# A change to a kernel

A Trainium2 kernel in raw Bass. Each change is traced through the code before it is run; then its result is given, and at the end why.

## The inputs

From the reference program:

~~~python
kernel_name = 'mk_adaln_ffn_d4_seqx_r4_4dc4d3'
~~~

The reference program's inputs, by name, type and shape:

~~~text
x: float32 [32, 64, 1024]
cond_512: float32 [32, 128]
L0_cond_weights: float32 [4, 64, 64, 3]
L0_cond_biases: float32 [4, 64]
L0_cond_mod_w: float32 [4, 64, 128]
L0_cond_mod_b: float32 [4, 64]
L0_ffn_weight: float32 [1024, 1024]
L0_ffn_bias: float32 [1024]
L1_cond_weights: float32 [4, 64, 64, 3]
L1_cond_biases: float32 [4, 64]
L1_cond_mod_w: float32 [4, 64, 128]
L1_cond_mod_b: float32 [4, 64]
L1_ffn_base_w: float32 [1024, 1024]
L1_ffn_base_b: float32 [1024]
L1_ffn_A: float32 [64, 1024]
L1_ffn_B: float32 [16, 1024, 64]
L1_ffn_router_w: float32 [16, 1024]
L2_cond_weights: float32 [4, 64, 64, 3]
L2_cond_biases: float32 [4, 64]
L2_cond_mod_w: float32 [4, 64, 128]
L2_cond_mod_b: float32 [4, 64]
L2_ffn_W_base: float32 [1024, 1024]
L2_ffn_b_base: float32 [1024]
L2_ffn_W_router: float32 [8, 1024]
L2_ffn_b_router: float32 [8]
L2_ffn_lora_A: float32 [8, 1024, 16]
L2_ffn_lora_B: float32 [8, 16, 1024]
L3_cond_weights: float32 [4, 64, 64, 3]
L3_cond_biases: float32 [4, 64]
L3_cond_mod_w: float32 [4, 64, 128]
L3_cond_mod_b: float32 [4, 64]
L3_ffn_U1: float32 [1024, 256]
L3_ffn_V1: float32 [256, 5504]
L3_ffn_U2: float32 [2752, 256]
L3_ffn_V2: float32 [256, 1024]
L3_ffn_b1: float32 [5504]
L3_ffn_b2: float32 [1024]
~~~

## The kernel

This version passes the check below. Parts that the changes do not touch are left out, as marked.

~~~python
import itertools
from contextlib import ExitStack
import numpy as np
import concourse.bass as bass
from concourse import mybir
F32 = mybir.dt.float32
F32R = mybir.dt.float32r
BF16 = mybir.dt.bfloat16
I32 = mybir.dt.int32
U32 = mybir.dt.uint32
ALU = mybir.AluOpType
ACT = mybir.ActivationFunctionType
# ... lines 13 to 16 left out
P = 128
B = 32
C = 64
L = 1024
NP = B // 2
KB = L // P
HALF = 512
# ... lines 24 to 29 left out
R1, E1 = 64, 16
R2, E2 = 16, 8
RANK, INTER = 256, 2752
NIB = (INTER + P - 1) // P
LAST_I = INTER - (NIB - 1) * P
SMALL = {1: R1 + E1, 2: E2 + E2 * R2}
PASSES = ((0, 0), (0, 1), (1, 0))
# ... lines 37 to 42 stand in the diff
        eng.wait_ge(sem, value)
class Steps:
    def __init__(self, sem):
        self.sem, self.n = sem, 0
    def __call__(self, eng, ins):
        self.n += 1
        ins.then_inc(self.sem, 1)
# ... lines 50 to 52 left out
def outer(t, n):
    return t.unsqueeze(2).broadcast_to([t.shape[0], t.shape[1], n])
# ... lines 55 to 58 left out
def in_planes(t):
    return t.rearrange("p (s m) -> p s m", s=2)
# ... lines 61 to 70 left out
def take_edges(g, XE, p, row, one):
    planes = in_planes(row)
# ... lines 73 to 106 left out
def program(nc, d, xs):
    with ExitStack() as root:
        sems = {}
        def sem(name):
            if name not in sems:
                sems[name] = root.enter_context(nc.semaphore(name))
            return sems[name]
        steps = {n: Steps(sem("steps_" + n)) for n in ("dve", "pool")}
        ps = root.enter_context(nc.psum_tensor("ps", [P, 8, HALF], F32))
# ... lines 116 to 118 left out
        for layer in range(DEPTH):
            with ExitStack() as keep:
                kept = {}
                def keep_sb(name, shape, dt):
                    kept[name] = keep.enter_context(nc.sbuf_tensor(f"{name}_{layer}", shape, dt))
                if layer == 0:
                    keep_sb("H_all", [P, NP, L], F32)
                    keep_sb("wq", [P, KB, L], BF16)
                    keep_sb("hmax", [P, NP], F32)
                    keep_sb("w_inv", [P, 1], F32)
                    keep_sb("xin", [P, 2, L], F32)
                    keep_sb("bias", [P, L], F32)
                    keep_sb("xb", [P, L], F32)
                    prepare(nc, d, xs[0], packs, K, kept, sem, steps, ps)
                if layer == 1:
# ... lines 134 to 139 stand in the diff
                    keep_sb("v1", [P, 2, 2, 2, P], F32)
                    keep_sb("v1_hi", [P, 2, 2, 2, P], F32R)
                    keep_sb("v1_lo", [P, 2, 2, 2, P], F32R)
                    keep_sb("u2", [P, 2, RANK], F32)
                    keep_sb("u2_hi", [P, 2, RANK], F32R)
                    keep_sb("u2_lo", [P, 2, RANK], F32R)
                    keep_sb("b1", [P, 2, 2 * NIB], F32)
                    keep_sb("v2", [P, 2, L], F32)
                    keep_sb("v2_hi", [P, 2, L], F32R)
                    keep_sb("v2_lo", [P, 2, L], F32R)
# ... lines 150 to 164 left out
        def sb(name, shape, dt=F32):
            return ctx.enter_context(nc.sbuf_tensor("p_" + name, shape, dt))
# ... lines 167 to 222 left out
            sp.dma_start(kept["bias"][:, :], d["ffn0_bias"].partition_broadcast(P)).then_inc(sem("l0_bias_loaded"), 16)
# ... lines 224 to 416 left out
def conv_phase(nc, layer, d, x_src, x_dst, pack, K, kept, sem, steps, ps):
    g0 = NP * layer
    n = layer + 1
    r0 = g0 - NP
    lay = f"l{layer}_"
    with_ffn = layer in (1, 2)
    with ExitStack() as ctx:
        def sb(name, shape, dt=F32):
            return ctx.enter_context(nc.sbuf_tensor(lay + name, shape, dt))
        def sb2(name, shape):
            return [sb(name + "_hi", shape, F32R), sb(name + "_lo", shape, F32R)]
# ... lines 428 to 431 left out
        EY = sb("EY", [P, 3, 2, B])
        Xs = sb2("x", [P, 2, HALF + 2])
        Us = sb2("u", [P, 2, HALF + 4])
        Zs = sb2("z", [P, 2, TAPS, C])
        As = [sb("a_hi", [P, 2, 6 * C], F32R), sb("a_lo", [P, 2, 4 * C], F32R)]
        Gs = sb2("g", [P, 2, HALF])
        g_f = sb("g_f", [P, 2, HALF])
        if layer == 0:
            xin, xb = kept["xin"], kept["xb"]
            xb_loaded, xb_ready, xb_stored = sem("l0_xb_loaded"), sem("l0_xb_ready"), sem("l0_xb_stored")
            stage = sb("stage", [P, HALF])
            wamax = sb("wamax", [P, KB])
            wr = sb("wr", [P, 1])
            qv = sb("qv", [P, HALF])
            qm = sb("qm", [P, HALF])
# ... lines 447 to 472 stand in the diff
            logit = sb("logit", [P, E2])
            cum = [sb(f"cum{i}", [P, 4 + E2]) for i in range(4)]
            sup = sb("sup", [P, E2])
            tau = sb("tau", [P, 4])
            gate = sb("gate", [P, E2])
            hg = sb("hg", [P, E2, R2])
            gsp = sb2("gt", [P, P])
            bsp = sb2("b", [P, L])
        with ExitStack() as early:
            def sb_early(name, shape, dt=F32):
                return early.enter_context(nc.sbuf_tensor(lay + name, shape, dt))
# ... lines 484 to 494 left out
        hs = sb("hs", [P, 2, HALF])
        if layer > 0:
            hsp = sb2("h", [P, KB, P])
            VEs = [t[:, :, :].rearrange("p k m -> p (k m)")[:, 0:B * 27] for t in hsp]
        else:
            VEs = [t[:, :] for t in sb2("ve", [P, B * 27])]
        if with_ffn:
            xr = sb("xr", [P, L])
        chunks = []
        if with_ffn:
            w_dram = d["ffn1_w" if layer == 1 else "ffn2_w"].rearrange("(k p) o -> k p o", p=P)
# ... lines 506 to 512 stand in the diff
            u_dram = d["ffn3_u1"].rearrange("(a k p) o -> a p k o", p=P, a=2)
            for a in range(2):
                chunks.append((u_dram[a], [t[:, a * 4:a * 4 + 4, :] for t in u1sp], 4 * RANK))
        counts = (0, KB + 1, KB + 2, 2)
        ch0 = sum(counts[:layer])
# ... lines 518 to 523 left out
        def staged(k):
            src, dst, width = chunks[k]
# ... lines 526 to 531 left out
        def wait_lo(eng, k):
            if k < POOL_CHUNKS:
                eng.wait_ge(lo_by_pool, pool0 + k + 1)
            else:
                eng.wait_ge(lo_by_dve, ch0 - pool0 + k - POOL_CHUNKS + 1)
# ... lines 537 to 554 left out
        side = [sem(f"side{i}" if layer else f"l0_side{i}") if layer or i != 1 else None for i in range(5)]
        side0 = [NP * k for k in ((0, 0, 0, 0), (0, 0, 0, 0), (1, 1, 0, 0), (2, 2, 1, 1))[layer]]
        if layer == 0:
            half_loaded, xe_loaded = sem(lay + "half_loaded"), sem(lay + "xe_loaded")
        else:
            chunk_hi = sem("chunk_hi")
# ... lines 561 to 570 stand in the diff
        @block.sync
        def _(sp):
            def load_next(p, free):
                sp.wait_ge(xl_ready, free)
                (load_planes if layer else load_rows)(sp, xin, x_loaded, x_src, p)
            def load_unbiased(p):
                sp.wait_ge(xb_stored, 16 * p)
                sp.dma_start(xb[:, :], x_src[bass.ds(p * P, P), :]).then_inc(xb_loaded, 16)
            def store_biased(p):
                sp.wait_ge(xb_ready, p + 1)
                sp.dma_start(x_dst[bass.ds(p * P, P), :], xb[:, :]).then_inc(xb_stored, 16)
            def load_chunk(k):
                if k >= SLOTS:
                    wait_lo(sp, k - SLOTS)
                sp.dma_start(staged(k), chunks[k][0]).then_inc(chunk_loaded[k % SLOTS], 16)
            def load_pack():
                sp.dma_start(c_raw[:, :], pack).then_inc(c_loaded, 16)
            def load_residual(p):
                sp.dma_start(xr[:, :], x_src[bass.ds(p * P, P), :]).then_inc(xr_loaded, 16)
            def store(p):
                sp.wait_ge(xo_ready, r0 + p + 1)
                sp.dma_start(x_dst[bass.ds(p * P, P), :], xr[:, :]).then_inc(x_stored, 16)
# ... lines 593 to 599 stand in the diff
            for k in range(min(2, len(chunks))):
                load_chunk(k)
            if layer == 0:
                def load_blocks(a, b):
                    for k in range(a, b):
                        if k >= AHEAD_W:
                            sp.wait_ge(side[0], k - AHEAD_W + 1)
# ... lines 607 to 610 left out
                load_blocks(AHEAD_W, KB)
# ... lines 612 to 623 left out
            def iteration(p, first, ahead):
                if layer == 0:
                    if not first:
                        sp.wait_ge(side[2], p)
                    sp.dma_start(stage[:, :],
                                 d["ffn0_w_halves"][bass.ds(p * P, P), :]).then_inc(half_loaded, 16)
# ... lines 630 to 637 left out
                if with_ffn and not first:
                    sp.wait_ge(x_stored, 16 * (r0 + p))
# ... lines 640 to 661 left out
            if with_ffn:
                store(NP - 1)
                sp.wait_ge(x_stored, 16 * (r0 + NP))
        @block.tensor
        def _(pe):
            def edges_u():
                pe.wait_ge(xe_ready, n)
                k = 0
                for t in range(TAPS):
                    for ws, ms in PASSES:
                        mm = nc.tensor.matmul(
# ... lines 673 to 678 left out
            def edges_p():
                pe.wait_ge(ue_ready, n)
                pe.wait_ge(g_summed, g0 + 1)
                for h in range(2):
                    rows = slice(h * C, h * C + C)
                    k = 0
                    for t in range(TAPS):
                        for ws, ms in PASSES:
                            mm = nc.tensor.matmul(
# ... lines 688 to 692 left out
            def edges_v():
                pe.wait_ge(pe_ready, n)
                for h in range(2):
                    k = 0
                    for t in range(2):
                        for ws, ms in PASSES:
                            mm = nc.tensor.matmul(
# ... lines 700 to 705 left out
            def edges_y():
                pe.wait_ge(ve_ready, n)
                k = 0
                for t in range(4):
                    for ws, ms in PASSES:
                        moving = VEs[ms].rearrange("p (b s k) -> p s k b", s=3, k=9)[:, :, t:t + 3:2, :]
                        mm = nc.tensor.matmul(
# ... lines 713 to 720 left out
            def conv0_half(p, h):
# ... lines 722 to 724 left out
                for t in range(2):
                    for ws, ms in PASSES:
                        mm = nc.tensor.matmul(ps[:, h, :], c_part[ws][:, B0 + t * P:B0 + (t + 1) * P],
                                              Xs[ms][:, h, t:t + HALF], start=(k == 0), stop=(k == 5))
                        k += 1
                mm.then_inc(c0_done, 1)
            def weights_a(p):
# ... lines 732 to 734 left out
                for t in range(2):
                    for ws, ms in PASSES:
                        mm = nc.tensor.matmul(
# ... lines 738 to 741 left out
                mm.then_inc(a_done, 1)
            def weights_g(p):
                pe.wait_ge(al_ready, 2 * (g0 + p) + 2)
                if with_ffn and not (isinstance(p, int) and p < 2):
                    pe.wait_ge(xo_ready, r0 + p - 1)
                for h in range(2):
                    k = 0
                    for ws, ms in PASSES:
                        for b in (0, 2):
# ... lines 751 to 757 left out
                            mm = nc.tensor.matmul(out, weights, moving, start=(k == 0), stop=(k == 5),
                                                  skip_group_check=True)
                            k += 1
                    mm.then_inc(g_done, 1)
# ... lines 762 to 764 left out
            def main_half(p, h):
# ... lines 766 to 772 left out
                for q in range(-1, 3):
                    at = (4 - 2 * q) * C
                    for ws, ms in PASSES:
                        mm = nc.tensor.matmul(ps[:, 3 + h, :], Gs[ws][:, h, at:at + P],
                                              Us[ms][:, h, 1 + q:1 + q + HALF], start=(k == 0), stop=(k == 11))
                        k += 1
                mm.then_inc(m_done, 1)
            def transpose_h(p):
                for h in range(2):
                    pe.wait_ge(hs_patched, 2 * (g0 + p) + h + 1)
                    for k in range(4):
                        mm = nc.tensor.transpose(ps[:, 3 + h, k * P:(k + 1) * P],
                                                 hs[:, h, k * P:(k + 1) * P], ident[:, :])
                mm.then_inc(t_done, 1)
            def ffn(p, ahead):
                pe.wait_ge(hl_ready, g0 + p + 1)
                if with_ffn and ahead:
                    pe.wait_ge(g_summed, g0 + p + 2)
                first = isinstance(p, int) and p == 0
                if with_ffn and not first:
                    pe.wait_ge(small_read, r0 + p)
                if layer == 3 and not first:
                    pe.wait_ge(side[3], side0[3] + p)
# ... lines 796 to 801 stand in the diff
                    if layer == 3:
                        for ws, ms in PASSES:
                            mm = nc.tensor.matmul(ps[:, 7, 0:RANK], hsp[ws][:, b, :], u1sp[ms][:, b, :],
# ... lines 805 to 811 stand in the diff
                mm.then_inc(small_done, 1)
                if layer == 3:
                    return
                if not first:
                    pe.wait_ge(xo_ready, r0 + p)
                k = 0
                for b in range(KB):
                    if first:
                        wait_lo(pe, b + 1)
                    if layer == 2 and b == 6:
                        pe.wait_ge(side[0], side0[0] + p + 1)
                        nc.tensor.transpose(ps[:, 7, 3 * P:4 * P], hg[:, :, :].rearrange("p e r -> p (e r)"),
                                            ident[:, :]).then_inc(side[1], 1)
                    for ws, ms in PASSES:
# ... lines 826 to 832 stand in the diff
                        wait_lo(pe, KB + 1)
                    pe.wait_ge(side[3], side0[3] + p + 1)
                    for k, (ws, ms) in enumerate(PASSES):
                        for o in range(2):
                            mm = nc.tensor.matmul(ps[:, 5 + o, :], gsp[ws][:, :],
                                                  bsp[ms][:, o * HALF:(o + 1) * HALF],
                                                  start=False, stop=(k == 2))
                mm.then_inc(ffn_done, 1)
            def transpose_p(p):
                pe.wait_ge(side[0], side0[0] + p + 1)
                for r in range(2):
                    mm = nc.tensor.transpose(ps[:, 7, (2 + r) * P:(3 + r) * P], pr[:, r * P:(r + 1) * P], ident[:, :])
                mm.then_inc(side[1], 1)
# ... lines 846 to 852 left out
            def iteration(p, first, ahead):
                if first:
# ... lines 855 to 865 left out
                    else:
                        pe.wait_ge(side[4], 1)
                        nc.tensor.transpose(ps[:, 7, 0:P], qm[:, 0:1].broadcast_to([P, P]),
                                            ident[:, :]).then_inc(side[4], 1)
# ... lines 870 to 889 left out
        def _(act):
# ... lines 891 to 912 left out
            def cross_g(p):
                act.wait_ge(g_done, 2 * (g0 + p) + 2)
                wait_pos(act, gl_ready, g0 + p)
                nc.scalar.activation(g_f[0:C, :, C:HALF], ps[C:P, 5:7, 0:TAPS7], ACT.Copy).then_inc(g_crossed, 1)
                nc.scalar.activation(g_f[C:P, :, 0:TAPS7], ps[0:C, 5:7, C:HALF], ACT.Copy).then_inc(g_crossed, 1)
# ... lines 918 to 920 left out
            def read_h(p, h):
# ... lines 922 to 924 left out
                nc.scalar.activation(hs[:, h, :], ps[:, 3 + h, :], ACT.Identity,
                                     bias=EY[:, 1, 0, bass.ds(h * NP + p, 1)],
                                     scale=dem3e[:, bass.ds(h * NP + p, 1)]).then_inc(hs_ready, 1)
            def split_h(p):
                act.wait_ge(t_done, g0 + p + 1)
                if layer > 0:
                    dst = hsp[0][:, :, :]
                else:
                    dst = kept["H_all"][:, bass.ds(p, 1), :].rearrange("p a (k t) -> p (a k) t", k=KB)
                nc.scalar.activation(dst.rearrange("p k (h c) -> p h k c", h=2),
                                     ps[:, 3:5, :].rearrange("p h (k c) -> p h k c", c=C),
                                     ACT.Copy).then_inc(hh_ready, 1)
            def chunk(k):
# ... lines 938 to 947 stand in the diff
                if layer == 3:
                    act.wait_ge(small_done, r0 + p + 1)
                    nc.scalar.activation(pr[:, :], ps[:, 7, 0:RANK], ACT.Copy).then_inc(side[0], 1)
            def tail_p(p):
                act.wait_ge(side[1], side0[1] + p + 1)
                nc.scalar.activation(kept["pt_hi"][:, :, bass.ds(p * P, P)],
                                     ps[:, 7, 2 * P:4 * P].rearrange("p (r t) -> p r t", r=2),
                                     ACT.Copy).then_inc(side[2], 1)
            def next_weights():
                act.wait_ge(c_loaded, 16 * (layer + 1))
                act.wait_ge(c0_done, 2 * (g0 + NP))
                nc.scalar.activation(c_part[0][:, :], c_raw[:, :], ACT.Copy).then_inc(chi_ready, 1)
            todo = iter(range(len(chunks)))
# ... lines 961 to 974 left out
            def quantise(i):
                act.wait_ge(half_loaded, 16 * (i + 1))
                act.wait_ge(side[3], i + 1)
                nc.scalar.activation(qv[:, :], stage[:, :], ACT.Copy, scale=wr[:, :]).then_inc(side[2], 1)
# ... lines 979 to 1046 left out
        def _(dve):
# ... lines 1048 to 1150 left out
            def wmax(k):
                dve.wait_ge(block_loaded[k % AHEAD_W], 16 * (k // AHEAD_W + 1))
                v.tensor_reduce(wamax[:, k:k + 1], whole_block(k), AX_X, ALU.max,
                                apply_absolute_value=True).then_inc(side[0], 1)
# ... lines 1155 to 1170 left out
            split_g(0)
            some_maxima(1)
            def tail(p):
                def link(j, ins):
                    ins.then_inc(chain, 1)
                    dve.wait_ge(chain, chain_len * p + j + 1)
# ... lines 1177 to 1208 stand in the diff
                    link(0, v.tensor_copy(small[:, :], ps[:, 7, 0:SMALL[2]]))
                    link(1, v.tensor_tensor(small[:, :], small[:, :],
                                            ps[:, 7, SMALL[2]:2 * SMALL[2]], ALU.add))
                    link(2, v.tensor_tensor(logit[:, :], small[:, 0:E2], router_bias[:, :], ALU.add))
                    carry(0)
                    link(3, v.max(cum[0][:, w], logit[:, :]))
                    for j in range(3):
                        s = 1 << j
                        link(4 + j, v.tensor_tensor(cum[j + 1][:, w], cum[j][:, w],
                                                    cum[j][:, 4 - s:4 - s + E2], ALU.add))
                    link(7, v.tensor_tensor(sup[:, :], cum[0][:, w], rank[:, :], ALU.mult))
                    link(8, v.scalar_tensor_tensor(sup[:, :], sup[:, :], 1.0, cum[3][:, w],
                                                   ALU.add, ALU.is_gt))
                    link(9, v.tensor_reduce(tau[:, 0:1], sup[:, :], AX_X, ALU.add))
                    link(10, v.scalar_tensor_tensor(sup[:, :], rank[:, :], tau[:, 0:1], cum[3][:, w],
# ... lines 1224 to 1229 left out
                    v.tensor_tensor(hg[:, :, :],
                                    small[:, E2:E2 + E2 * R2].rearrange("p (e r) -> p e r", e=E2),
                                    outer(gate[:, :], R2), ALU.mult).then_inc(side[0], 1)
                    dve.wait_ge(side[2], side0[2] + p + 1)
                    v.tensor_tensor(gsp[1][:, :], ps[:, 7, 3 * P:4 * P], gsp[0][:, :].bitcast(F32),
                                    ALU.subtract).then_inc(side[3], 1)
                    dve.wait_ge(side[3], side0[3] + p + 1)
                    v.tensor_copy(tau[:, 0:1], tau[:, 0:1]).then_inc(small_read, 1)
                if with_ffn:
                    dve.wait_ge(ffn_done, r0 + p + 1)
                    dve.wait_ge(xr_biased, r0 + p + 1)
                    x2 = xr[:, :].rearrange("p (s c m) -> p s c m", s=2, c=2)
                    v.tensor_tensor(x2, ps[:, 5:7, :].rearrange("p c (m s) -> p s c m", s=2), x2, ALU.add).then_inc(xo_ready, 1)
            def tail_p(p):
                dve.wait_ge(side[2], side0[2] + p + 1)
                cols = bass.ds(p * P, P)
                v.tensor_tensor(kept["pt_lo"][:, :, cols],
                                ps[:, 7, 2 * P:4 * P].rearrange("p (r t) -> p r t", r=2),
                                kept["pt_hi"][:, :, cols].bitcast(F32), ALU.subtract).then_inc(side[3], 1)
# ... lines 1249 to 1251 left out
            if layer in (1, 2):
                dve.wait_ge(side[4], 8 * layer * (layer + 1))
            def quantise(i):
                dve.wait_ge(side[2], i + 1)
                v.tensor_scalar(qm[:, :].bitcast(I32), qv[:, :].bitcast(I32), 0x7F800000, None,
                                ALU.bitwise_and).then_inc(chain, 1)
                dve.wait_ge(chain, 3 * i + 1)
                v.tensor_scalar(qm[:, :], qm[:, :], 2.0 ** -6, 1.5 * 2 ** 20, ALU.max,
                                ALU.mult).then_inc(chain, 1)
                dve.wait_ge(chain, 3 * i + 2)
                v.tensor_tensor(qv[:, :], qv[:, :], qm[:, :], ALU.add).then_inc(chain, 1)
                dve.wait_ge(chain, 3 * i + 3)
                dst = kept["wq"][:, :, :].rearrange("p k (o m) -> p (k o) m", o=2)[:, bass.ds(i, 1), :]
                v.tensor_tensor(dst.rearrange("p a m -> p (a m)"), qv[:, :], qm[:, :],
                                ALU.subtract).then_inc(side[3], 1)
            def first_pair():
# ... lines 1268 to 1279 left out
                if layer == 0:
                    dve.wait_ge(side[0], KB)
                    v.tensor_reduce(qm[:, 0:1], wamax[:, :], AX_X, ALU.max).then_inc(side[4], 1)
# ... lines 1283 to 1340 left out
        def _(pool):
# ... lines 1342 to 1361 left out
            def biased(p):
                pool.wait_ge(xb_loaded, 16 * (p + 1))
                g.tensor_tensor(xb[:, :], xb[:, :], kept["bias"][:, :], ALU.add).then_inc(xb_ready, 1)
# ... lines 1365 to 1376 left out
            def patch(p):
                for h in range(2):
                    pool.wait_ge(hs_ready, 2 * (g0 + p) + h + 1)
                    carry_over(g, hs[:, h, :].rearrange("p (a b) -> p a b", b=2)[:, 0:HALF // 2:HALF // 2 - 1, :],
                               EY[:, 0:3:2, :, bass.ds(h * NP + p, 1)].rearrange("p s m a -> p s (m a)"),
                               ones[:, :]).then_inc(hs_patched, 1)
            def iteration(p, first, ahead):
                patch(p)
                if layer == 0:
                    biased(p)
                if with_ffn:
                    pool.wait_ge(xr_loaded, 16 * (r0 + p + 1))
                    g.tensor_tensor(xr[:, :], xr[:, :], bias[:, :], ALU.add).then_inc(xr_biased, 1)
                if layer == 2:
# ... lines 1391 to 1396 stand in the diff
        def sb(name, shape, dt=F32):
            return ctx.enter_context(nc.sbuf_tensor("q_" + name, shape, dt))
        amax = sb("amax", [P, 2])
        inv = sb("inv", [P, 3])
        value = sb("value", [P, 2, L])
        magic = sb("magic", [P, 2, L])
        quant = sb("quant", [P, 2, KB, P], BF16)
        xr = sb("xr", [P, 2, L])
# ... lines 1405 to 1407 left out
        (amax_part, amax_all, inv_ready, value_ready, mask_ready, magic_ready, sum_ready,
         quant_ready, mm_done, xo_ready) = (sem(s) for s in names)
# ... lines 1410 to 1420 left out
        def _(sp):
            def load(p, s):
                sp.dma_start(xr[:, s, :], x_dst[bass.ds(p * P, P), :]).then_inc(xr_loaded[s], 16)
            def store(p, s):
                sp.wait_ge(xo_ready, p + 1)
                sp.dma_start(x_dst[bass.ds(p * P, P), :], xo[:, s, :]).then_inc(stored[s], 16)
# ... lines 1427 to 1439 left out
        def _(pool):
            with pool.Fori(0, NP // 2) as j:
                for s in range(2):
                    pool.wait_ge(xo_ready, 2 * j + s + 1)
# ... lines 1444 to 1501 left out
        def _(pe):
# ... lines 1503 to 1505 left out
            def body(p, s, first):
# ... lines 1507 to 1509 left out
                for k in range(KB):
                    for o in range(2):
                        mm = nc.tensor.matmul(ps[:, 2 * s + o, :], quant[:, s, k, :],
# ... lines 1513 to 1516 left out
def expert_delta(nc, d, x_src, x_dst, K, kept, sem, steps, ps):
    comb, res = kept["comb"], kept["res"]
    with ExitStack() as ctx:
        def sb(name, shape, dt=F32):
            return ctx.enter_context(nc.sbuf_tensor("e_" + name, shape, dt))
# ... lines 1522 to 1526 left out
        xr = sb("xr", [P, 2, L])
        xo = sb("xo", [P, 2, L])
        b_dram = d["ffn1_b"].rearrange("(k p) o -> k p o", p=P)
        (b_hi, b_lo, g_ready, t_done, gh_ready, gl_ready, mm_done, xo_ready, edges_taken) = (
            sem("e_" + s) for s in ("b_hi", "b_lo", "g_ready", "t_done", "gh_ready", "gl_ready",
                                    "mm_done", "xo_ready", "edges_taken"))
# ... lines 1533 to 1538 left out
        def _(sp):
            def load(p, s):
                sp.dma_start(xr[:, s, :], x_src[bass.ds(p * P, P), :]).then_inc(xr_loaded[s], 16)
            def store(p, s):
                sp.wait_ge(xo_ready, p + 1)
                sp.dma_start(x_dst[bass.ds(p * P, P), :], xo[:, s, :]).then_inc(stored[s], 16)
# ... lines 1545 to 1559 left out
        def _(pe):
# ... lines 1561 to 1569 left out
            def product(p, s, first):
                pe.wait_ge(gl_ready, p + 1)
                if not first:
                    pe.wait_ge(xo_ready, p - 1)
                n = 0
                for k in range(KB):
                    if isinstance(p, int) and p == 0:
                        pe.wait_ge(b_lo, k + 1)
                    for ws, ms in PASSES:
                        for o in range(2):
                            mm = nc.tensor.matmul(ps[:, 2 + 2 * s + o, :], gsp[ws][:, s, k, :],
# ... lines 1581 to 1583 left out
                mm.then_inc(mm_done, 1)
# ... lines 1585 to 1598 left out
        def _(act):
# ... lines 1600 to 1605 left out
            def split_b(k):
                nc.scalar.activation(bsp[0][:, k, :], raw(k), ACT.Copy).then_inc(b_hi, 1)
            act.wait_ge(sem("e_b_ahead"), 16 * AHEAD)
            split_b(0)
            hi(0, 0, True)
            for k in range(1, KB):
# ... lines 1612 to 1617 stand in the diff
                hi(2 * j + 1, 1, False)
        @block.vector
        def _(dve):
            v = nc.vector
            def build(p, s, first):
                if not first:
                    dve.wait_ge(t_done, p - 1)
                v.tensor_tensor(G[:, s, :, :],
                                comb[:, bass.ds(p, 1), :].rearrange("p a e -> p e a").broadcast_to([P, E1, R1]),
                                res[:, bass.ds(p, 1), :].broadcast_to([P, E1, R1]), ALU.mult).then_inc(g_ready, 1)
# ... lines 1628 to 1631 left out
            def finish(p, s, first):
# ... lines 1633 to 1637 left out
                v.tensor_tensor(xo[:, s, :].rearrange("p (t c m) -> p t c m", t=2, c=2),
                                ps[:, 2 + 2 * s:4 + 2 * s, :].rearrange("p c (m t) -> p t c m", t=2),
                                xr[:, s, :].rearrange("p (t c m) -> p t c m", t=2, c=2),
                                ALU.add).then_inc(xo_ready, 1)
            build(0, 0, True)
            build(1, 1, True)
            lo(0, 0)
            for k in range(KB):
# ... lines 1646 to 1651 stand in the diff
            finish(0, 0, True)
            build(3, 1, False)
            def turn(j, first):
                lo(2 * j + 1, 1)
                finish(2 * j - 1, 1, first)
                build(2 * j + 2, 0, False)
# ... lines 1658 to 1668 left out
        def _(pool):
            with pool.Fori(0, NP // 2) as j:
                for s in range(2):
                    pool.wait_ge(xo_ready, 2 * j + s + 1)
# ... lines 1673 to 1675 left out
def load_gated(sp, d, kept, loaded, i, s, m):
    v1_dram = d["ffn3_v1"].rearrange("(r p) (g i) -> p r g i", p=P, g=2)
    for r in range(2):
        sp.dma_start(kept["v1"][:, s, r, :, 0:m], v1_dram[:, r, :, bass.ds(i * P, m)]).then_inc(loaded, 16)
    sp.dma_start(kept["u2"][0:m, s, :], d["ffn3_u2"][bass.ds(i * P, m), :]).then_inc(loaded, 16)
def gated_ffn(nc, d, x_src, x_dst, kept, sem, steps, ps):
    pt = [kept["pt_hi"], kept["pt_lo"]]
    T = B * C // 2
    NT = T // P
    with ExitStack() as ctx:
        def sb(name, shape, dt=F32):
            return ctx.enter_context(nc.sbuf_tensor("f_" + name, shape, dt))
# ... lines 1688 to 1690 left out
        bias = sb("bias", [P, L])
# ... lines 1692 to 1695 left out
        xr = sb("xr", [P, NT, L])
# ... lines 1697 to 1719 left out
        def _(sp):
            sp.dma_start(bias_n[:, :], d["ffn3_bias"].partition_broadcast(P)).then_inc(bias_loaded, 16)
# ... lines 1722 to 1742 left out
        def _(pe):
            for half in range(2):
                def gate_up(n, s, g, short):
# ... lines 1746 to 1751 left out
                    for gu in range(2):
                        k = 0
                        for r in range(2):
                            for ws, ms in PASSES:
                                mm = nc.tensor.matmul(ps[0:m, 2 * g + gu, :], v1sp[ws][:, s, r, gu, 0:m],
# ... lines 1757 to 1759 left out
                def project(i, n, s, g, short):
# ... lines 1761 to 1767 left out
                    for r in range(2):
                        for k, (ws, ms) in enumerate(PASSES):
                            mm = nc.tensor.matmul(ps[:, 4 + 2 * g + r, :],
# ... lines 1771 to 1785 left out
                for t in range(NT):
# ... lines 1787 to 1790 left out
                    for r in range(2):
                        for ws, ms in PASSES:
                            for o in range(2):
                                mm = nc.tensor.matmul(ps[:, 4 + 2 * s + o, :], zsp[ws][:, r, t * P:(t + 1) * P],
# ... lines 1795 to 1799 left out
        def _(act):
# ... lines 1801 to 1813 left out
            def silu(i, n, g, m):
                act.wait_ge(gu_done, 2 * n + g + 1)
                nc.scalar.activation(gate[0:m, g, :], ps[0:m, 2 * g, :], ACT.Silu,
                                     bias=b1[0:m, 0, bass.ds(2 * i + g, 1)]).then_inc(silu_ready, 1)
# ... lines 1818 to 1952 left out
def kernel(**inputs):
# ... lines 1954 to 1962 left out
    for i in range(n_buf - 1):
        xs.append(nc.dram_tensor(f"x_{i + 1}", (B * C, L), F32, kind="Internal").ap())
    xs.append(nc.dram_tensor("out", (B * C, L), F32, kind="ExternalOutput").ap())
# ... lines 1966 to 1968 left out
~~~

## The check

Each version is built for the chip and then run in the instruction-level simulator with its race detector on. The run must end, and the outputs must be finite and agree with the reference within bounds. A version can fail by a data race, a semaphore race, a deadlock, NaN or inf, wrong values, a read of memory that it has not written, or a refusal by the build. The simulator fills memory that was never written with NaN and refuses most reads of bytes that still belong to an earlier tile.

## Change 1, to the kernel above

~~~diff
--- before.py
+++ after.py
@@ -37,6 +37,9 @@
 B0, C1, CU, C3, C4, UT, CT = 0, 2 * P, 5 * P, 8 * P, 10 * P, 14 * P, 17 * P
 CW = 19 * P
 TAPS7 = 7 * C
+THIRD = (L + R1 + E1) // 3
+REST = L - 2 * THIRD
+ROUTE_LINKS = 13
 XW, UW, PW = 10, 8, 6
 def wait_pos(eng, sem, value):
     if not isinstance(value, int) or value > 0:
@@ -134,6 +137,11 @@
                     keep_sb("comb", [P, NP, E1], F32)
                     keep_sb("res", [P, NP, R1], F32)
                     keep_sb("b_raw", [P, AHEAD, L], F32)
+                    keep_sb("small", [P, SMALL[1]], F32)
+                    for name, width in (("iota", E1), ("top", 8), ("nmax", 1), ("ex", E1), ("esum", 1), ("prob", E1),
+                                        ("indexf", 2), ("den", 2), ("pick", 2), ("carrier", 3)):
+                        keep_sb(name, [P, width], F32)
+                    keep_sb("index", [P, 8], U32)
                 if layer == 3:
                     keep_sb("pt_hi", [P, 2, B * C], F32R)
                     keep_sb("pt_lo", [P, 2, B * C], F32R)
@@ -447,26 +455,19 @@
         else:
             stage = kept["b_raw"] if layer == 1 else sb("stage", [P, SLOTS, KB * SMALL[2] if layer == 2 else L])
         if with_ffn:
-            carrier = sb("carrier", [P, 3])
             bias = sb("bias", [P, L])
-            wsp = sb2("w", [P, KB, L])
-            both_m = sb("m", [P, KB, 2 * SMALL[layer]], F32R)
-            msp = [both_m[:, :, i * SMALL[layer]:(i + 1) * SMALL[layer]] for i in range(2)]
-            small = sb("small", [P, SMALL[layer]])
+            if layer == 1:
+                wsp = sb2("w", [P, KB, 3 * THIRD])
+                msp = [t[:, :, L:3 * THIRD] for t in wsp]
+            else:
+                carrier = sb("carrier", [P, 3])
+                wsp = sb2("w", [P, KB, L])
+                both_m = sb("m", [P, KB, 2 * SMALL[2]], F32R)
+                msp = [both_m[:, :, i * SMALL[2]:(i + 1) * SMALL[2]] for i in range(2)]
+                small = sb("small", [P, SMALL[2]])
         if layer == 3:
             u1sp = sb2("u1", [P, KB, RANK])
             pr = sb("pr", [P, RANK])
-        if layer == 1:
-            iota = sb("iota", [P, E1])
-            top = sb("top", [P, 8])
-            nmax = sb("nmax", [P, 1])
-            ex = sb("ex", [P, E1])
-            esum = sb("esum", [P, 1])
-            prob = sb("prob", [P, E1])
-            index = sb("index", [P, 8], U32)
-            indexf = sb("indexf", [P, 2])
-            den = sb("den", [P, 2])
-            pick = sb("pick", [P, 2])
         if layer == 2:
             rank = sb("rank", [P, E2])
             router_bias = sb("router_bias", [P, E2])
@@ -506,7 +507,7 @@
             m_dram = d["ffn1_m" if layer == 1 else "ffn2_m"].rearrange("(k p) o -> p k o", p=P)
             chunks.append((m_dram, msp, KB * SMALL[layer]))
             for k in range(KB):
-                chunks.append((w_dram[k], [t[:, k, :] for t in wsp], L))
+                chunks.append((w_dram[k], [t[:, k, 0:L] for t in wsp], L))
         if layer == 2:
             chunks.append((d["ffn2_b"], [t[:, :] for t in bsp], L))
         if layer == 3:
@@ -561,10 +562,12 @@
             lo_by_pool, lo_by_dve = sem("lo_by_pool"), sem("lo_by_dve")
             small_done = sem("small_done")
         if layer < 3:
-            chain, chain_len = sem(lay + "chain"), 13 + layer
+            chain, chain_len = sem(lay + "chain"), 15
         if with_ffn:
             bias_loaded, small_read, ffn_done, xr_loaded, xr_biased, xo_ready, x_stored = (sem(s) for s in (
                 "bias_loaded", "small_read", "ffn_done", "xr_loaded", "xr_biased", "xo_ready", "x_stored"))
+        if layer == 1:
+            x_part = chain
         if layer == 2:
             xe_taken = sem(lay + "xe_taken")
         block = ctx.enter_context(nc.Block())
@@ -593,7 +596,7 @@
             if with_ffn:
                 sp.dma_start(bias_n[:, :], d[f"ffn{layer}_bias"].partition_broadcast(P)).then_inc(bias_loaded, 16)
             if layer == 1:
-                sp.dma_start(iota[:, :], d["count16"].partition_broadcast(P)).then_inc(side[4], 16)
+                sp.dma_start(kept["iota"][:, :], d["count16"].partition_broadcast(P)).then_inc(side[4], 16)
             if layer == 2:
                 sp.dma_start(rank[:, :], d["count8"].partition_broadcast(P)).then_inc(side[4], 16)
                 sp.dma_start(router_bias[:, :], d["ffn2_router_bias"].partition_broadcast(P)).then_inc(side[4], 16)
@@ -796,6 +799,20 @@
                 k = 0
                 if first and layer < 3:
                     wait_lo(pe, 0)
+                if layer == 1:
+                    if not first:
+                        pe.wait_ge(xo_ready, r0 + p)
+                    for b in range(KB):
+                        if first:
+                            wait_lo(pe, b + 1)
+                        for ws, ms in PASSES:
+                            for o in range(3):
+                                mm = nc.tensor.matmul(ps[:, 5 + o, 0:THIRD], hsp[ws][:, b, :],
+                                                      wsp[ms][:, b, o * THIRD:(o + 1) * THIRD],
+                                                      start=(k == 0), stop=(k == 3 * KB - 1))
+                            k += 1
+                    mm.then_inc(ffn_done, 1)
+                    return
                 for b in range(KB):
                     if first and layer == 3 and b % 4 == 0:
                         wait_lo(pe, b // 4)
@@ -805,7 +822,7 @@
                                                   start=(k == 0), stop=(k == 3 * KB - 1))
                             k += 1
                     else:
-                        for ws, m in ((0, 2 * SMALL[layer]), (1, SMALL[layer])):
+                        for ws, m in ((0, 2 * SMALL[2]), (1, SMALL[2])):
                             mm = nc.tensor.matmul(ps[:, 7, 0:m], hsp[ws][:, b, :], both_m[:, b, 0:m],
                                                   start=(k == 0), stop=(k == 2 * KB - 1), skip_group_check=True)
                             k += 1
@@ -826,7 +843,7 @@
                         for o in range(2):
                             mm = nc.tensor.matmul(ps[:, 5 + o, :], hsp[ws][:, b, :],
                                                   wsp[ms][:, b, o * HALF:(o + 1) * HALF],
-                                                  start=(k == 0), stop=(layer == 1 and k == 3 * KB - 1))
+                                                  start=(k == 0), stop=False)
                         k += 1
                 if layer == 2:
                     if first:
@@ -938,10 +955,8 @@
                 act.wait_ge(chunk_loaded[k % SLOTS], 16 * loads_of(k))
                 nc.scalar.activation(chunks[k][1][0], staged(k), ACT.Copy).then_inc(chunk_hi, 1)
             def tail(p):
-                if layer == 1:
-                    act.wait_ge(side[0], side0[0] + p + 1)
-                    nc.scalar.activation(ex[:, :], small[:, R1:R1 + E1], ACT.Exp, bias=nmax[:, :],
-                                         accum_out=esum[:, :]).then_inc(side[1], 1)
+                if layer == 1 and not (isinstance(p, int) and p == 0):
+                    route_exp(nc, act, kept, p - 1, sem)
                 if layer == 2:
                     act.wait_ge(side[1], side0[1] + p + 1)
                     nc.scalar.activation(gsp[0][:, :], ps[:, 7, 3 * P:4 * P], ACT.Copy).then_inc(side[2], 1)
@@ -1177,32 +1192,21 @@
                 def carry(j):
                     v.memset(carrier[:, j:j + 1], 0.0)
                 if layer == 1:
-                    dve.wait_ge(small_done, r0 + p + 1)
-                    link(0, v.tensor_copy(small[:, :], ps[:, 7, 0:SMALL[1]]))
-                    link(1, v.tensor_tensor(small[:, :], small[:, :],
-                                            ps[:, 7, SMALL[1]:2 * SMALL[1]], ALU.add))
-                    carry(0)
-                    link(2, v.max(top[:, :], small[:, R1:R1 + E1]))
-                    v.tensor_copy(kept["res"][:, bass.ds(p, 1), :], small[:, 0:R1].unsqueeze(1))
-                    v.tensor_scalar(nmax[:, :], top[:, 0:1], -1.0, None, ALU.mult).then_inc(side[0], 1)
-                    dve.wait_ge(side[1], side0[1] + p + 1)
-                    link(3, v.reciprocal(den[:, 0:1], esum[:, :]))
-                    link(4, v.tensor_scalar(prob[:, :], ex[:, :], den[:, 0:1], None, ALU.mult))
-                    carry(1)
-                    link(5, v.max(top[:, :], prob[:, :]))
-                    carry(2)
-                    link(6, v.max_index(index[:, :], top[:, :], prob[:, :]))
-                    link(7, v.tensor_copy(indexf[:, :], index[:, 0:2]))
-                    link(8, v.tensor_tensor(den[:, 1:2], top[:, 0:1], top[:, 1:2], ALU.add))
-                    link(9, v.tensor_scalar(den[:, 1:2], den[:, 1:2], 1e-6, None, ALU.add))
-                    link(10, v.reciprocal(den[:, 1:2], den[:, 1:2]))
-                    link(11, v.tensor_scalar(pick[:, :], top[:, 0:2], den[:, 1:2], 0.5, ALU.mult, ALU.mult))
-                    link(12, v.tensor_scalar(prob[:, :], iota[:, :], indexf[:, 0:1], pick[:, 0:1],
-                                             ALU.is_equal, ALU.mult))
-                    link(13, v.tensor_scalar(ex[:, :], iota[:, :], indexf[:, 1:2], pick[:, 1:2],
-                                             ALU.is_equal, ALU.mult))
-                    v.tensor_tensor(kept["comb"][:, bass.ds(p, 1), :].rearrange("p a e -> p (a e)"),
-                                    prob[:, :], ex[:, :], ALU.add).then_inc(small_read, 1)
+                    if not (isinstance(p, int) and p == 0):
+                        route(nc, dve, kept, p - 1, sem)
+                    dve.wait_ge(ffn_done, r0 + p + 1)
+                    v.tensor_copy(kept["small"][:, :], ps[:, 7, REST:THIRD]).then_inc(small_read, 1)
+                    dve.wait_ge(xr_biased, r0 + p + 1)
+                    planes = in_planes(xr[:, :])
+                    x2 = planes[:, :, 0:THIRD].rearrange("p s (c m) -> p s c m", c=2)
+                    by_rest = planes[:, :, THIRD:HALF]
+                    v.tensor_tensor(x2, ps[:, 5:7, 0:THIRD].rearrange("p c (m s) -> p s c m", s=2), x2,
+                                    ALU.add).then_inc(x_part, 1)
+                    dve.wait_ge(x_part, r0 + p + 1)
+                    dve.wait_ge(small_read, r0 + p + 1)
+                    v.tensor_tensor(by_rest, ps[:, 7, 0:REST].rearrange("p (m s) -> p s m", s=2), by_rest,
+                                    ALU.add).then_inc(xo_ready, 1)
+                    return
                 if layer == 2:
                     dve.wait_ge(small_done, r0 + p + 1)
                     w = slice(4, 4 + E2)
@@ -1391,6 +1395,41 @@
                     pool.wait_ge(xo_ready, r0 + p + 1)
                     take_edges(g, XE, p, xr[:, :], ones[:, :]).then_inc(xe_taken, 1)
             over_pairs(pool, iteration)
+def route(nc, dve, kept, p, sem):
+    v = nc.vector
+    links, nmax_ready, ex_ready = sem("r_links"), sem("side0"), sem("side1")
+    iota, top, nmax, ex, esum, prob, index, indexf, den, pick, carrier, small = (kept[k] for k in (
+        "iota", "top", "nmax", "ex", "esum", "prob", "index", "indexf", "den", "pick", "carrier", "small"))
+    def link(j, ins):
+        ins.then_inc(links, 1)
+        dve.wait_ge(links, ROUTE_LINKS * p + j + 1)
+    def carry(j):
+        v.memset(carrier[:, j:j + 1], 0.0)
+    dve.wait_ge(sem("small_read"), p + 1)
+    carry(0)
+    link(0, v.max(top[:, :], small[:, R1:R1 + E1]))
+    v.tensor_copy(kept["res"][:, bass.ds(p, 1), :], small[:, 0:R1].unsqueeze(1))
+    v.tensor_scalar(nmax[:, :], top[:, 0:1], -1.0, None, ALU.mult).then_inc(nmax_ready, 1)
+    dve.wait_ge(ex_ready, p + 1)
+    link(1, v.reciprocal(den[:, 0:1], esum[:, :]))
+    link(2, v.tensor_scalar(prob[:, :], ex[:, :], den[:, 0:1], None, ALU.mult))
+    carry(1)
+    link(3, v.max(top[:, :], prob[:, :]))
+    carry(2)
+    link(4, v.max_index(index[:, :], top[:, :], prob[:, :]))
+    link(5, v.tensor_copy(indexf[:, :], index[:, 0:2]))
+    link(6, v.tensor_tensor(den[:, 1:2], top[:, 0:1], top[:, 1:2], ALU.add))
+    link(7, v.tensor_scalar(den[:, 1:2], den[:, 1:2], 1e-6, None, ALU.add))
+    link(8, v.reciprocal(den[:, 1:2], den[:, 1:2]))
+    link(9, v.tensor_scalar(pick[:, :], top[:, 0:2], den[:, 1:2], 0.5, ALU.mult, ALU.mult))
+    link(10, v.tensor_scalar(prob[:, :], iota[:, :], indexf[:, 0:1], pick[:, 0:1], ALU.is_equal, ALU.mult))
+    link(11, v.tensor_scalar(ex[:, :], iota[:, :], indexf[:, 1:2], pick[:, 1:2], ALU.is_equal, ALU.mult))
+    link(12, v.tensor_tensor(kept["comb"][:, bass.ds(p, 1), :].rearrange("p a e -> p (a e)"),
+                             prob[:, :], ex[:, :], ALU.add))
+def route_exp(nc, act, kept, p, sem):
+    act.wait_ge(sem("side0"), p + 1)
+    nc.scalar.activation(kept["ex"][:, :], kept["small"][:, R1:R1 + E1], ACT.Exp, bias=kept["nmax"][:, :],
+                         accum_out=kept["esum"][:, :]).then_inc(sem("side1"), 1)
 def fp8_ffn(nc, x_dst, K, kept, sem, steps, ps):
     H_all, wq, hmax, w_inv = (kept[n] for n in ("H_all", "wq", "hmax", "w_inv"))
     with ExitStack() as ctx:
@@ -1612,6 +1651,7 @@
                 if k >= AHEAD:
                     act.wait_ge(loaded[k - AHEAD], 16)
                 split_b(k)
+            route_exp(nc, act, kept, NP - 1, sem)
             hi(1, 1, True)
             with act.Fori(1, NP // 2) as j:
                 hi(2 * j, 0, False)
@@ -1646,6 +1686,7 @@
                 dve.wait_ge(b_hi, k + 1)
                 v.tensor_tensor(bsp[1][:, k, :], raw(k), bsp[0][:, k, :].bitcast(F32),
                                 ALU.subtract).then_inc(b_lo, 1)
+            route(nc, dve, kept, NP - 1, sem)
             lo(1, 1)
             build(2, 0, False)
             lo(2, 0)
~~~

### Trace

1. Hunks in order.
   - Constants: THIRD=(1024+64+16)//3=368, REST=1024-736=288, ROUTE_LINKS=13.
   - Layer 1 keeps: `small`, `iota`, `top`, `nmax`, `ex`, `esum`, `prob`, `indexf`, `den`, `pick`, `carrier` and `index` move into `kept`.
   - `conv_phase` buffers: in layer 1 `wsp` becomes [P, 8, 1104] and `msp` is its columns 1024:1104. Layer 2 keeps the old forms.
   - Chunks write `t[:, k, 0:L]`.
   - `chain_len` becomes 15, and `x_part = chain` in layer 1.
   - The iota DMA targets `kept["iota"]`.
   - PE `ffn`: a layer 1 branch writes banks 5, 6 and 7, increments `ffn_done` and returns. Two later expressions specialise to layer 2.
   - ACT `tail`: `route_exp` for p-1.
   - DVE `tail`: `route` for p-1, then a copy from bank 7 and two adds into `xr`.
   - New functions `route` and `route_exp`, and one trailing call of each in `expert_delta`.

2. Do the three output pieces cover the columns? Bank 5 holds columns 0:368, bank 6 holds 368:736, and bank 7 holds 736:1104. Bank 7 columns 0:288 are the last 288 FFN outputs, and 288:368 are the 80 small outputs, equal to SMALL[1]=64+16. Each output takes 368*4=1472 bytes, below the 2048 of a bank. k runs 0..23 and `start` is set once per bank at k=0, so the three groups clear only their own banks. Geometry is sound.

3. Do the adds land at the right channels? Column j=2m+s of bank 5+c is channel 2(184c+m)+s, so it belongs in plane s at 184c+m. `planes[:, :, 0:THIRD]` split with c=2 gives m=184, which agrees. Bank 7 column 2m+s belongs at 368+m, and `THIRD:HALF` is 144 wide, twice 144 being 288. Values match, and the two writes are disjoint.

4. Is `xr` stored before both adds finish? The first add increments `x_part`, which DVE awaits at p+1 (r0=0 in layer 1), with one increment per p. The second add increments `xo_ready`, and `store` waits for that at r0+p+1. Closed.

5. Can PE overwrite bank 7 too soon? `ffn(p)` for p>0 waits `small_read >= p` and, by the new line, `pe.wait_ge(xo_ready, r0 + p)`. The small copy and the rest add both have completed by then. In the other direction, DVE waits `ffn_done >= p+1` before reading any of the three banks. Closed both ways.

6. First use of weights: `wait_lo(pe, 0)` covers the m chunk, and `wait_lo(pe, b + 1)` covers w chunk b. At b=0 the third output reads columns 736:1104 of row 0, which come from w chunk 0 and the m chunk. Both have landed. Space in `wsp` grows from 65,536 to 70,656 bytes while `both_m` of 5,120 disappears, an equal exchange. The roughly 620 kept bytes now also live through `expert_delta`, whose total cannot be formed.

7. Routing order. In DVE `tail(1)`, `route(p=0)` waits `small_read >= 1`, takes the maximum, then increments side0 to 1. ACT `tail(1)` calls `route_exp(0)`, waits side0 >= 1 and increments side1 to 1, and DVE awaits that. Only then does DVE overwrite `small` for p=1. `r_links` waits are 13p+j+1 with 13 links (0..12), so the count holds at p=0, at p=7 (91+j+1) and at p=15. The `res` copy reads `small` ahead of awaited links on DVE, a strict FIFO engine.

8. Last route: in `expert_delta` DVE calls `route(NP-1)` after consuming every `b_hi`, and ACT calls `route_exp(NP-1)` after every `split_b`. ACT awaits side0=16, which DVE's route supplies; DVE awaits side1=16, which ACT supplies. `small_read` reached 16 in layer 1. There is no cycle, and both side semaphores end at 16, matching side0 offsets (16, 16) for layer 2.

9. Which increments vanish with the removed path? In layer 1 the early `return` skips `mm.then_inc(small_done, 1)`, and the DVE's layer 1 wait on `small_done` is gone too. Layer 1 itself is therefore consistent. Is `small_done` local to a layer? It is made by `small_done = sem("small_done")` with no `lay` prefix, and `sem` returns the cached semaphore from `sems`. Its count carries over.

10. Count in layer 2: g0=32 and r0=32-16=16. DVE `tail(0)` runs the unchanged `dve.wait_ge(small_done, r0 + p + 1)`, so it needs 17. Before the change, layer 1 supplied 16 and layer 2's first `ffn` the 17th. After the change layer 1 supplies 0. Layer 2's PE `ffn(0)` raises the count to 1.

11. Could PE run on and bring the count to 17? In layer 2 at b=6, `ffn(0)` waits `side[0] >= 16+0+1`. That increment comes from DVE's `hg` multiply, which lies after the blocked `small_done` wait. Layer 1 routing left side0 at exactly 16, so the 17th is missing. PE stops in `ffn(0)` with `small_done` at 1, and DVE stops at 17. Neither can release the other. Moreover only 16 increments exist in all of layer 2, fewer than 17.

12. Could a left-out line clear or top up the semaphore? The old offsets r0+p+1 fit exactly one increment per pair in every layer, so an unseen reset or extra increment would contradict the passing version.

13. Other carried counts: `ffn_done`, `small_read` and `xo_ready` each gain 16 in layer 1, as before. Layer 2's chain is a separate `l2_chain` and its length 13+2=15 is unchanged. side[4] is still 16 after layer 1. Only `small_done` has lost its contribution.

14. Weighing: layer 1 and the expert phase trace cleanly, apart from an untotalled space sum with small growth. The certain fault on every schedule is the cross-layer count of `small_done`: the first pair of layer 2 should hang with DVE waiting for 17 at value 1 and PE waiting on side0. The forecast is a deadlock.

Verdict before the run: it deadlocks (chance of passing: 3 in 100).

### Result

The version deadlocked.

~~~text
DeadlockException: Deadlock detected!
simulate(): machine quiescent with 46 timeline(s) still parked — deadlock:
  core 0 I-4768: parked on SemWait { wait: SyncWait { sync_type: semaphore, id: 192, ant_name: Some("side0"), wait_mode: sem_ge_imm, wait_value: Some(17), wait_reg: None }, receive_overhead_ns: 29 }
  core 0 I-5471: parked on SemWait { wait: SyncWait { sync_type: semaphore, id: 193, ant_name: Some("side1"), wait_mode: sem_ge_imm, wait_value: Some(17), wait_reg: None }, receive_overhead_ns: 8 }
  core 0 I-5781: parked on SemWait { wait: SyncWait { sync_type: semaphore, id: 200, ant_name: Some("small_done"), wait_mode: sem_ge_imm, wait
~~~

## Trying a fix

Steps 9 to 11 found it: PE's `side0` wait and ACT's `side1` wait for 17 depend on DVE, parked at `small_done`, whose value is cut off. Layer 1 adds nothing, so both printed waits, layer 3's included, must count `NP` fewer; that needs no dummy increment.

~~~diff
--- before.py
+++ after.py
@@ -962,5 +962,5 @@
                     nc.scalar.activation(gsp[0][:, :], ps[:, 7, 3 * P:4 * P], ACT.Copy).then_inc(side[2], 1)
                 if layer == 3:
-                    act.wait_ge(small_done, r0 + p + 1)
+                    act.wait_ge(small_done, r0 - NP + p + 1)
                     nc.scalar.activation(pr[:, :], ps[:, 7, 0:RANK], ACT.Copy).then_inc(side[0], 1)
             def tail_p(p):
@@ -1209,5 +1209,5 @@
                     return
                 if layer == 2:
-                    dve.wait_ge(small_done, r0 + p + 1)
+                    dve.wait_ge(small_done, r0 - NP + p + 1)
                     w = slice(4, 4 + E2)
                     link(0, v.tensor_copy(small[:, :], ps[:, 7, 0:SMALL[2]]))
~~~

Layer 2 now waits for p + 1 and layer 3 for 16 + p + 1, exactly the counts after their own PE increments. This releases DVE, then `side0` and `side1`. A left-out wait on `small_done` with the old offset would still hang, and a fault after layer 2's first pair could have been hidden. Buffers and their sizes do not change, and layer 1 and the expert phase already ran, so a pass is likely. Chance of passing: 88 in 100.

The patched version passed the check.

The pass confirms that the two recounted waits clear the hang and that nothing behind the first pair of layer 2 fails the check; it was not run on a chip. It does not prove the layer 3 line alone, since no run tested that hunk without the other. The patch cures the fault: each wait still counts its own pair's increment, with no overlap given up and all of the change kept. No other printed wait names `small_done`.

## Why change 1 failed

The rule comes from the code: a wait cannot pass a count that no instruction supplies. Before the change, each pair of layers 1, 2 and 3 gave one increment, which made r0 the right base in every layer. A chip would hang too (not run). The Trainium skill's "Debugging Trainium Hangs" lists unsatisfiable semaphore waits as a usual cause.

The trace in hindsight. The forecast was right, and by the real cause. Steps 9 to 11 decided it, and they hold. The message adds a parked wait on side1, which the trace did not follow. The stale layer 3 wait, 33 at its first pair where 32 increments in all would exist by its end, was also left out of the trace.

Step 12 inferred from the passing version that no left-out line tops up the count; the result bears it out. The space sum left open in step 6 is settled for the build, since the failing version reached simulation. The patched version settles the routing and the bank 7 handling under the simulator.

To carry over. When a change removes increments of a semaphore whose count carries over from layer to layer, here by an early return, recount every later layer's wait whose base assumes the earlier layer's share.
